# A change to a kernel

A Trainium2 kernel in raw Bass. Each change is traced through the code before it is run; then its result is given, and at the end why.

## The inputs

From the reference program:

~~~python
kernel_name = 'mk_sandwich_d1_jaxref_r8_7ac624'
~~~

The reference program's inputs, by name, type and shape:

~~~text
L0_attn_hidden_states: float32 [4, 256, 512]
L0_attn_Wq: float32 [4096, 512]
L0_attn_Wk_down: float32 [256, 512]
L0_attn_Wv_down: float32 [256, 512]
L0_attn_Wk_up: float32 [1024, 256]
L0_attn_Wv_up: float32 [1024, 256]
L0_attn_Wo: float32 [512, 4096]
L0_ffn_gate_w: float32 [16, 512]
L0_ffn_w_gate_up: float32 [16, 256, 512]
L0_ffn_w_down: float32 [16, 512, 128]
L0_ffn_shared_w_gate_up: float32 [1024, 512]
L0_ffn_shared_w_down: float32 [512, 512]
~~~

## The kernel

This version passes the check below. Parts that the changes do not touch are left out, as marked.

~~~python
from contextlib import ExitStack
import concourse.bass as bass
from concourse import mybir
ALU = mybir.AluOpType
ACT = mybir.ActivationFunctionType
AX_X = mybir.AxisListType.X
F32 = mybir.dt.float32
F32R = mybir.dt.float32r
P = 128
EPS = 1e-5
MASKED = -1e30
B, S, HID = 4, 256, 512
NG, HPG, D = 8, 4, 128
T = B * S
TILES = T // P
CH = HID // P
PAIR = 2 * S
STEPS = 8
NSTEP = NG * STEPS
QT = (slice(0, P), slice(P, 3 * P))
SMAX = 4
NE, INTER, SHARED = 16, 128, 512
NX = NE + SHARED // INTER
HALF = 512
UNITS = 2 * NX
def build_program(nc, x, w_lat, w_q, w_o, w_kv, w_gate, w_gu, w_dn, out):
# ... lines 27 to 29 left out
    with top:
        def sem(name):
            return top.enter_context(nc.semaphore(name))
        def allocate(stack):
            return lambda name, shape, dt=F32: stack.enter_context(nc.sbuf_tensor(name, shape, dt))
        psS = top.enter_context(nc.psum_tensor("psS", [P, 2, 512], F32))
        psT = top.enter_context(nc.psum_tensor("psT", [P, 2, 512], F32))
        psO = top.enter_context(nc.psum_tensor("psO", [P, 512], F32))
        psQ = top.enter_context(nc.psum_tensor("psQ", [P, 512], F32))
        psW = top.enter_context(nc.psum_tensor("psW", [P, 512], F32))
        psKV = top.enter_context(nc.psum_tensor("psKV", [P, 512], F32))
        bank_gate = [psS[:, 0, :], psS[:, 1, :]]
        bank_up = [psT[:, 0, :], psT[:, 1, :]]
        bank_down = [psO[:], psQ[:], psW[:], psKV[:]]
        bank_turn = [psS[:, t % 2, :] for t in range(TILES)]
        bank_turn += [psQ[:], psKV[:], psQ[:], psKV[:], psT[:, 1, :], psQ[:], psKV[:], psW[:]]
        bank_first_up = psS[:, 1, :]
        bank_last_tile = psT[:, 0, :]
        bank_logits = psT[:, 0, :]
        bank_lat = [psT[:, 0, :], psT[:, 1, :], psO[:]]
        sb = allocate(top)
        ident = sb("ident", [P, P])
        mask = sb("mask", [P, 3 * P])
        zero = sb("zero", [P, 1])
        waiter = sb("waiter", [P, 4])
        xT_hi = sb("xT_hi", [P, CH, T], F32R)
        xT_lo = sb("xT_lo", [P, CH, T], F32R)
# ... lines 57 to 62 left out
        rstd = sb("rstd", [P, TILES])
        shift = sb("shift", [P, TILES])
# ... lines 65 to 71 left out
        x_in = sa("x_in", [P, TILES, HID])
        wl_raw = sa("wl_raw", [P, CH, HID])
        wl_hi = sa("wl_hi", [P, CH, HID], F32R)
        wl_lo = sa("wl_lo", [P, CH, HID], F32R)
# ... lines 76 to 81 left out
        def pair_of(name, shape, dt=F32R):
            return sa(f"{name}_hi", shape, dt), sa(f"{name}_lo", shape, dt)
# ... lines 84 to 115 left out
        def cut_weights(j):
            gu_hi[j] = sf(f"gu_hi{j}", [P, CH, 256], F32R)
            gu_lo[j] = sf(f"gu_lo{j}", [P, CH, 256], F32R)
            dn_hi[j] = sf(f"dn_hi{j}", [P, HID], F32R)
            dn_lo[j] = sf(f"dn_lo{j}", [P, HID], F32R)
# ... lines 121 to 131 left out
        first = sf("first", [P, TILES, NE])
# ... lines 133 to 145 left out
        wl_landed = sem("wl_landed")
# ... lines 147 to 156 left out
        bn_done = sem("bn_done")
        aggr_done = sem("aggr_done")
        veps_done = sem("veps_done")
        rstd_done = sem("rstd_done")
        shift_done = sem("shift_done")
        normed = sem("normed")
        x1_added_pool = sem("x1_added_pool")
        x1_added_dve = sem("x1_added_dve")
        turn_mm = sem("turn_mm")
        xT_hi_done = sem("xT_hi_done")
        xT_lo_done = sem("xT_lo_done")
        wl_hi_done = sem("wl_hi_done")
        wl_lo_done = sem("wl_lo_done")
        lat_mm = sem("lat_mm")
        lat_even_done = sem("lat_even_done")
        lat_odd_done = sem("lat_odd_done")
        lat_k_hi_done = sem("lat_k_hi_done")
        lat_k_lo_done = sem("lat_k_lo_done")
        wk_hi_done = sem("wk_hi_done")
        wk_cut = sem("wk_cut")
# ... lines 177 to 180 left out
        score_mm = sem("score_mm")
# ... lines 182 to 199 left out
        w_added = sem("w_added")
# ... lines 201 to 206 left out
        router_step = sem("router_step")
# ... lines 208 to 211 left out
        g_mm = sem("g_mm")
        u_mm = sem("u_mm")
        silu_done = sem("silu_done")
        hid_done = sem("hid_done")
# ... lines 216 to 221 left out
        y_added_pool = sem("y_added_pool")
        def fp(t):
            return t.bitcast(F32)
        def wait(eng, s, value):
            if not (isinstance(value, int) and value <= 0):
                eng.wait_ge(s, value)
        order = [("x", p) for p in range(4)]
        order += [("a", 0), ("b", 0), ("a", 1), ("b", 1), ("a", 2), ("a", 3), ("b", 2), ("b", 3)]
        order += [("y", p) for p in range(4)]
        nth = {what: i for i, what in enumerate(order)}
        def groups(eng, body):
            body(0, True, False)
            with eng.Fori(1, NG - 1) as g:
                body(g, False, False)
            body(NG - 1, False, True)
        block = top.enter_context(nc.Block())
        @block.sync
        def _(sp):
            for i in range(4):
                sp.dma_start(x_in[:, 2 * i:2 * i + 2, :], x_tiles[:, 2 * i:2 * i + 2, :]).then_inc(x_in_landed[i], 16)
                if i == 1:
                    sp.dma_start(wl_raw[:], w_lat.rearrange("p (c n) -> p c n", c=CH)).then_inc(wl_landed, 16)
            def pieces(g, first, last):
                if first:
# ... lines 246 to 285 left out
        def _(pool):
            nc.gpsimd.memset(ident[:], 0.0).then_inc(const_step, 1)
            nc.gpsimd.memset(neg_half[:], -0.5).then_inc(const_step, 1)
            nc.gpsimd.memset(zero[:], 0.0).then_inc(const_step, 1)
            pool.wait_ge(const_step, 3)
            nc.gpsimd.affine_select(out=ident[:], in_=ident[:], compare_op=ALU.not_equal, fill=1.0, base=0,
                                    pattern=[[-1, P]], channel_multiplier=1).then_inc(consts_ready, 1)
            def scale_and_shift(what):
                i, t = nth[what], 2 * what[1]
                pool.wait_ge(veps_done, 2 * i + 2)
                nc.gpsimd.tensor_tensor(rstd[:, t:t + 2], veps[:, t:t + 2], neg_half[:], ALU.pow).then_inc(rstd_done, 1)
                pool.wait_ge(rstd_done, i + 1)
                nc.gpsimd.tensor_tensor(shift[:, t:t + 2], neg_mean[:, t:t + 2], rstd[:, t:t + 2],
                                        ALU.mult).then_inc(shift_done, 1)
            for p in range(4):
                scale_and_shift(("x", p))
            def round_to(dst, src):
                z = zero[:]
                for n in src.shape[2:]:
                    z = z.rearrange("p (a b) -> p a b", b=1) if len(z.shape) < len(src.shape) else z
                return nc.gpsimd.tensor_tensor(dst, src, z.to_broadcast(list(src.shape)), ALU.add)
            def cut_queries(g, h, first):
                if not first:
                    wait(pool, q_mm, 8 * g + h - 3)
                wait(pool, raw_landed[2 * (h % 2)], 32 * g + 16 * (h // 2) + 16)
                src = raw[:, 2 * (h % 2), :].rearrange("p (c d) -> p c d", c=CH)
                round_to(wq_hi[:, h], src).then_inc(wq_hi_done, 1)
                wait(pool, wq_hi_done, 4 * g + h + 1)
                nc.gpsimd.tensor_tensor(wq_lo[:, h], src, fp(wq_hi[:, h]), ALU.subtract).then_inc(wq_cut, 1)
            def cut_keys(g, first):
                wait(pool, wkv_landed, 16 * g + 16)
                if not first:
                    wait(pool, kv_mm, 4 * g)
                round_to(wk_hi[:], wkv[:, 0]).then_inc(wk_hi_done, 1)
                wait(pool, wk_hi_done, g + 1)
                nc.gpsimd.tensor_tensor(wk_lo[:], wkv[:, 0], fp(wk_hi[:]), ALU.subtract).then_inc(wk_cut, 1)
            def cut_outputs(g, h, first):
                if first:
                    pool.wait_ge(lat_mm, 8)
                elif h == 0:
                    wait(pool, w_mm, 8 * g - 8)
                wait(pool, raw_landed[2 * (h % 2) + 1], 32 * g + 16 * (h // 2) + 16)
                src = raw[:, 2 * (h % 2) + 1, :]
                slot = g % 2
                round_to(wo_hi[:, slot, h], src).then_inc(wo_hi_done, 1)
                wait(pool, wo_hi_done, 4 * g + h + 1)
                nc.gpsimd.tensor_tensor(wo_lo[:, slot, h], src, fp(wo_hi[:, slot, h]),
                                        ALU.subtract).then_inc(wo_cut, 1)
            def cut(g, first, last):
# ... lines 335 to 342 left out
                cut_keys(0, True)
                nc.gpsimd.memset(mask[:], 0.0).then_inc(const_step, 1)
                pool.wait_ge(const_step, 4)
                for at in (0, 2 * P):
                    nc.gpsimd.affine_select(out=mask[:, at:at + P], in_=mask[:, at:at + P], compare_op=ALU.is_ge,
                                            fill=MASKED, base=0, pattern=[[-1, P]],
                                            channel_multiplier=1).then_inc(consts_ready, 1)
                for h in range(1, HPG):
                    cut_queries(0, h, True)
                nc.gpsimd.memset(acc[:, TILES - 2:, :], 0.0).then_inc(acc_zeroed, 1)
                for h in range(HPG):
                    cut_outputs(0, h, True)
            groups(pool, cut)
            def residual(p):
                pool.wait_ge(x1_landed[p], 16)
                for k in range(2):
                    t = 2 * p + k
                    pool.wait_ge(normed, 2 * nth["a", p] + k + 1)
                    nc.gpsimd.tensor_tensor(x1[:, t, :], x1[:, t, :], acc[:, t, :], ALU.add).then_inc(x1_added_pool, 1)
            def cut_gate_up(i, j, first):
                e = 2 * i + j
                wait(pool, gu_landed[j], 16 * i + 16)
                if not first:
                    wait(pool, u_mm, 2 * e - 2)
                round_to(gu_hi[j][:], gu_raw[j][:]).then_inc(gu_hi_done, 1)
                wait(pool, gu_hi_done, e + 1)
                nc.gpsimd.tensor_tensor(gu_lo[j][:], gu_raw[j][:], fp(gu_hi[j][:]), ALU.subtract).then_inc(gu_cut, 1)
            def cut_down(i, j, first):
                e = 2 * i + j
                wait(pool, dn_landed[j], 16 * i + 16)
                if not first:
                    wait(pool, d_mm, 8 * e - 8)
                round_to(dn_hi[j][:], dn_raw[j][:]).then_inc(dn_hi_done, 1)
                wait(pool, dn_hi_done, e + 1)
                nc.gpsimd.tensor_tensor(dn_lo[j][:], dn_raw[j][:], fp(dn_hi[j][:]), ALU.subtract).then_inc(dn_cut, 1)
            scale_and_shift(("a", 0))
            residual(0)
            scale_and_shift(("b", 0))
            pool.wait_ge(o_mm, NSTEP - 4)
            cut_gate_up(0, 0, True)
            scale_and_shift(("a", 1))
            residual(1)
            pool.wait_ge(gate_landed, 16)
            round_to(w_g_cut[:, :, 0, :], w_g[:]).then_inc(gate_hi_done, 1)
            pool.wait_ge(gate_hi_done, 1)
            nc.gpsimd.tensor_tensor(w_g_cut[:, :, 1, :], w_g[:], fp(w_g_cut[:, :, 0, :]),
                                    ALU.subtract).then_inc(gate_cut, 1)
            scale_and_shift(("b", 1))
            scale_and_shift(("a", 2))
            cut_down(0, 0, True)
            for what in (("a", 3), ("b", 2), ("b", 3)):
                scale_and_shift(what)
            pool.wait_ge(score_mm, 2 * NSTEP)
            cut_gate_up(0, 1, True)
            cut_down(0, 1, True)
            with pool.Fori(1, NX // 2) as pair:
                for j in range(2):
                    cut_gate_up(pair, j, False)
                    cut_down(pair, j, False)
            for p in range(4):
                scale_and_shift(("y", p))
                for t in ((), (0, 1, 2, 3), (), ())[p]:
                    pool.wait_ge(normed, 2 * nth["y", 0] + t + 1)
                    nc.gpsimd.tensor_tensor(acc2[:, t, :], acc2[:, t, :], x1[:, t, :],
                                            ALU.add).then_inc(y_added_pool, 1)
        @block.tensor
        def _(pe):
            def three(dst, hi_l, lo_l, hi_r, lo_r, start, stop):
                nc.tensor.matmul(dst, hi_l, hi_r, start=start, stop=False)
                nc.tensor.matmul(dst, hi_l, lo_r, start=False, stop=False)
                return nc.tensor.matmul(dst, lo_l, hi_r, start=False, stop=stop)
            def turn(i, src):
                for c in range(CH):
                    mm = nc.tensor.transpose(bank_turn[i][:, c * P:(c + 1) * P], src[:, c * P:(c + 1) * P], ident[:])
                mm.then_inc(turn_mm, 1)
            pe.wait_ge(consts_ready, 1)
            for t in range(4):
                pe.wait_ge(normed, t + 1)
                wait(pe, xT_lo_done, t - 1)
                turn(t, x_in[:, t, :])
            def latents(j):
                half, hp = j // 4, j % 4
                pe.wait_ge(xT_lo_done, 4 * half + 4)
                wait(pe, lat_even_done, 4 * (j - 2))
                wait(pe, lat_odd_done, 4 * (j - 2))
                rows = slice(hp * P, (hp + 1) * P)
                cols = slice(half * PAIR, (half + 1) * PAIR)
                for c in range(CH):
                    if j == 0:
                        pe.wait_ge(wl_lo_done, c + 1)
                    mm = three(bank_lat[j % 3], wl_hi[:, c, rows], wl_lo[:, c, rows],
                               xT_hi[:, c, cols], xT_lo[:, c, cols], c == 0, c == CH - 1)
                mm.then_inc(lat_mm, 1)
            for j in range(4):
                latents(j)
                t = 4 + j
                pe.wait_ge(normed, t + 1)
                wait(pe, xT_lo_done, t - 1)
                turn(t, x_in[:, t, :])
            def keys(u, par):
                cols = slice(par * PAIR, (par + 1) * PAIR)
                for c in range(2):
                    mm = three(psKV[:], wk_hi[:, c, :], wk_lo[:, c, :], lat_k_hi[:, c, cols], lat_k_lo[:, c, cols],
                               c == 0, c == 1)
                mm.then_inc(kv_mm, 1)
# ... lines 448 to 454 left out
            def queries(h, par):
                for c in range(CH):
                    mm = three(psQ[:], wq_hi[:, h, c, :], wq_lo[:, h, c, :],
                               xT_hi[:, c, par * PAIR:(par + 1) * PAIR], xT_lo[:, c, par * PAIR:(par + 1) * PAIR],
                               c == 0, c == CH - 1)
                mm.then_inc(q_mm, 1)
# ... lines 461 to 508 left out
            for h in range(HPG):
# ... lines 510 to 520 left out
                if h == 1:
                    scores(0, 0)
            def gate_up_tiles(part, bank, p):
                cols, at = slice(p * 2 * P, (p + 1) * 2 * P), slice(p % 2 * 2 * P, (p % 2 + 1) * 2 * P)
                weights = slice(part * P, (part + 1) * P)
                for c in range(CH):
                    mm = three(bank[:, at], gu_hi[0][:, c, weights], gu_lo[0][:, c, weights],
                               xT_hi[:, c, cols], xT_lo[:, c, cols], c == 0, c == CH - 1)
                return mm
            def turn_x1(t):
                pe.wait_ge(normed, 2 * nth["b", t // 2] + t % 2 + 1)
                bank_read, count = ((q_lo_done, NSTEP), (kv_lo_done, 4 * NG), (xT_lo_done, TILES + 1),
                                    (xT_lo_done, TILES + 2), (pT_lo_done, NSTEP), (xT_lo_done, TILES + 3),
                                    (xT_lo_done, TILES + 4), (w_added, NSTEP))[t]
                pe.wait_ge(bank_read, count)
                turn(TILES + t, xn[:, t % 4, :])
            def steps(g, first, last):
                for l in range(STEPS):
                    n = STEPS * g + l
                    par, s = l // 4, l % 4
# ... lines 541 to 580 left out
            def logits_by_expert(th):
                if th == 0:
                    pe.wait_ge(gate_cut, 1)
                    pe.wait_ge(o_lo_done, NSTEP)
                else:
                    pe.wait_ge(by_expert_done, th)
                cols = slice(th * HALF, (th + 1) * HALF)
                for c in range(CH):
                    weights = w_g_cut[:, c, :, :].rearrange("p a e -> p (a e)")
                    nc.tensor.matmul(psO[0:2 * NE, :], weights, xT_hi[:, c, cols], start=c == 0, stop=False)
                    mm = nc.tensor.matmul(psO[0:2 * NE, :], weights, xT_lo[:, c, cols], start=False, stop=c == CH - 1)
                mm.then_inc(by_expert_mm, 1)
            def logits_by_token(th):
                pe.wait_ge(by_expert_done, th + 1)
                if th == 0:
                    pe.wait_ge(w_added, NSTEP)
                for t in range(4 * th, 4 * th + 4):
                    for part in range(2):
                        mm = nc.tensor.matmul(bank_logits[:, t * NE:(t + 1) * NE], by_expert[:, t * P:(t + 1) * P],
                                              ident[0:2 * NE, part * NE:(part + 1) * NE],
                                              start=part == 0, stop=part == 1)
                mm.then_inc(router_mm, 1)
            def gate(w, e, th, j, first):
                if th == 0:
                    wait(pe, gu_cut, e + 1)
                if not first:
                    wait(pe, silu_done, w - 1)
                cols = slice(th * HALF, (th + 1) * HALF)
                for c in range(CH):
                    mm = three(bank_gate[th], gu_hi[j][:, c, 0:P], gu_lo[j][:, c, 0:P],
                               xT_hi[:, c, cols], xT_lo[:, c, cols], c == 0, c == CH - 1)
                mm.then_inc(g_mm, 1)
            def up(w, th, j, first):
                if not first:
                    wait(pe, hid_done, w - 1)
                cols = slice(th * HALF, (th + 1) * HALF)
                for c in range(CH):
                    mm = three(bank_up[th], gu_hi[j][:, c, P:2 * P], gu_lo[j][:, c, P:2 * P],
                               xT_hi[:, c, cols], xT_lo[:, c, cols], c == 0, c == CH - 1)
                mm.then_inc(u_mm, 1)
            def down(w, e, th, j, first):
                wait(pe, hid_lo_done, w + 1)
                if th == 0:
                    wait(pe, dn_cut, e + 1)
                for i in range(4):
                    if not first:
                        wait(pe, d_added, 4 * w + i - 3)
                    elif w == 0 and i == 0:
                        pe.wait_ge(by_expert_done, 2)
                    at = slice(i * P, (i + 1) * P)
                    three(bank_down[i], hid_hi[th][:, at], hid_lo[th][:, at], dn_hi[j][:], dn_lo[j][:],
                          True, True).then_inc(d_mm, 1)
            pe.wait_ge(xT_lo_done, TILES + 4)
            gate_up_tiles(0, bank_gate[0], 1).then_inc(g_mm, 1)
            gate_up_tiles(1, bank_first_up, 1).then_inc(u_mm, 1)
            logits_by_expert(0)
            logits_by_token(0)
            turn_x1(4)
            turn_x1(5)
            pe.wait_ge(xT_lo_done, TILES + 6)
            pe.wait_ge(hid_done, 1)
            gate_up_tiles(0, bank_gate[1], 2)
            turn_x1(6)
            turn_x1(7)
            gate_up_tiles(1, bank_up[1], 2)
            pe.wait_ge(xT_lo_done, 2 * TILES)
            logits_by_expert(1)
            gate_up_tiles(0, bank_gate[1], 3).then_inc(g_mm, 1)
            logits_by_token(1)
            gate_up_tiles(1, bank_up[1], 3).then_inc(u_mm, 1)
            def pair_units(i, first, last):
                for j in range(2):
                    for th in range(2):
                        w = 4 * i + 2 * j + th
                        if last and w == UNITS - 1:
                            down(w - 1, NX - 1, 0, 1, False)
                        if not (first and w < 2):
                            gate(w, 2 * i + j, th, j, False)
                            if first and w == 2:
                                pe.wait_ge(router_step, 2)
                            up(w, th, j, False)
                        if last and w == UNITS - 1:
                            down(w, NX - 1, 1, 1, False)
                        elif not (first and j == 0 and th == 0):
                            pj, pth = (j, 0) if th == 1 else (1 - j, 1)
                            down(w - 1, 2 * i + j - (1 - th), pth, pj, first and j == 0)
# ... lines 667 to 671 left out
        def _(dve):
            def stats(what, src):
                i, t = nth[what], 2 * what[1]
                for k in range(2):
                    nc.vector.bn_stats(bn[:, t + k, :], src[:, t + k, :]).then_inc(bn_done, 1)
                for k in range(2):
                    dve.wait_ge(bn_done, 2 * i + k + 1)
                    nc.vector.bn_aggr(mean_var[:, t + k, :], bn[:, t + k, :]).then_inc(aggr_done, 1)
                dve.wait_ge(aggr_done, 2 * i + 2)
                nc.vector.tensor_scalar(veps[:, t:t + 2], mean_var[:, t:t + 2, 1], EPS, None,
                                        ALU.add).then_inc(veps_done, 1)
                nc.vector.tensor_scalar(neg_mean[:, t:t + 2], mean_var[:, t:t + 2, 0], -1.0, None,
                                        ALU.mult).then_inc(veps_done, 1)
            def turned(i):
                t = i % TILES
                dve.wait_ge(xT_hi_done, i + 1)
                nc.vector.tensor_tensor(xT_lo[:, :, t * P:(t + 1) * P],
                                        bank_turn[i].rearrange("p (c q) -> p c q", c=CH),
                                        fp(xT_hi[:, :, t * P:(t + 1) * P]), ALU.subtract).then_inc(xT_lo_done, 1)
            def latent_low(c):
                dve.wait_ge(wl_hi_done, c + 1)
                nc.vector.tensor_tensor(wl_lo[:, c, :], wl_raw[:, c, :], fp(wl_hi[:, c, :]),
                                        ALU.subtract).then_inc(wl_lo_done, 1)
            def x_stats(p):
                dve.wait_ge(x_in_landed[p], 16)
                stats(("x", p), x_in)
            x_stats(0)
            x_stats(1)
            turned(0)
            turned(1)
            latent_low(0)
            turned(2)
            turned(3)
            for c in range(1, CH):
                latent_low(c)
            x_stats(2)
            x_stats(3)
            def latents(j, e, copy):
                half, hp = j // 4, j % 4
                src = bank_lat[j % 3][64 * e:64 * e + 64, :].rearrange("p (b t c r) -> p r c b t", b=2, t=32, c=4)
                for r in range(2):
                    for i, part in enumerate((lat_k, lat_v)):
                        dst = part[64 * r:64 * r + 64, :, half * PAIR:(half + 1) * PAIR].rearrange(
                            "p c (b t) -> p c b t", b=2)[:, :, :, (2 * hp + e) * 32:(2 * hp + e) * 32 + 32]
                        copy(dst, src[:, r, 2 * i:2 * i + 2])
            def odd_latents(j):
                dve.wait_ge(lat_mm, j + 1)
                latents(j, 1, lambda d, s: nc.vector.tensor_copy(d, s).then_inc(lat_odd_done, 1))
            def keys_low(half):
                dve.wait_ge(lat_k_hi_done, half + 1)
                cols = slice(half * PAIR, (half + 1) * PAIR)
                nc.vector.tensor_tensor(lat_k_lo[:, :, cols], lat_k[:, :, cols], fp(lat_k_hi[:, :, cols]),
                                        ALU.subtract).then_inc(lat_k_lo_done, 1)
            for j in range(4):
                odd_latents(j)
                turned(4 + j)
            keys_low(0)
            def low_part(count_sem, count, dst_lo, src, dst_hi, done):
                wait(dve, count_sem, count)
                nc.vector.tensor_tensor(dst_lo, src, fp(dst_hi), ALU.subtract).then_inc(done, 1)
            def k_low(count, par):
                low_part(kv_hi_done, count, k_lo[par][:], psKV[:], k_hi[par][:], kv_lo_done)
            def v_low(count, par):
                low_part(kv_hi_done, count, v_lo[par][:].rearrange("p t d -> p (t d)"), psKV[:],
                    v_hi[par][:].rearrange("p t d -> p (t d)"), kv_lo_done)
            def q_low(count, par, h):
                low_part(q_hi_done, count, q_lo[par][:, h], psQ[:].rearrange("p (b t q) -> p b t q", b=2, t=2)[:, :, 1, :],
                    q_hi[par][:, h], q_lo_done)
            def row_max(n, l):
                for j in range(2):
                    wait(dve, score_mm, 2 * n + j + 1)
                    if j == 0:
                        wait(dve, pT_mm, n - 1)
                    nc.vector.memset(waiter[:, 2 * (l % 2) + j:2 * (l % 2) + j + 1], 0.0)
                    for qt, ks in enumerate((slice(0, P), slice(P, 3 * P))):
                        nc.vector.tensor_tensor_reduce(
                            out=s_sb[l % 2][:, j, ks], in0=psS[:, j, ks], in1=mask[:, ks],
                            scale=float(D) ** -0.5, scalar=-3e38, op0=ALU.add, op1=ALU.max,
                            accum_out=smax[:, l % 2, 2 * j + qt:2 * j + qt + 1]).then_inc(score_max, 1)
                wait(dve, score_max, SMAX * n + SMAX)
                nc.vector.tensor_scalar(nmax[:, l % 2, :], smax[:, l % 2, :], -1.0, None,
                                        ALU.mult).then_inc(nmax_done, 1)
            def normalise_probs(n, l):
                wait(dve, exp_done, 4 * n + 4)
                nc.vector.reciprocal(rinv[:, l % 2, :], rsum[:, l % 2, :]).then_inc(rinv_done, 1)
                wait(dve, rinv_done, n + 1)
                for i in range(4):
                    p = s_sb[l % 2][:, i // 2, QT[i % 2]]
                    nc.vector.tensor_scalar(p, p, rinv[:, l % 2, i:i + 1], None, ALU.mult).then_inc(prob_done, 1)
            dve.wait_ge(consts_ready, 3)
            for h in range(HPG):
                q_low(h + 1, 0, h)
                if h < 2:
                    (k_low if h == 0 else v_low)(h + 1, 0)
                odd_latents(4 + h)
                if h == 1:
                    row_max(0, 0)
                if h == 2:
                    normalise_probs(0, 0)
            keys_low(1)
            dve.wait_ge(acc_zeroed, 1)
            def attn_stats(p):
                dve.wait_ge(w_added, NSTEP - 8 + 2 * p + 2)
                stats(("a", p), acc)
            def residual(p):
                dve.wait_ge(x1_landed[p], 16)
                for k in range(2):
                    t = 2 * p + k
                    dve.wait_ge(normed, 2 * nth["a", p] + k + 1)
                    nc.vector.tensor_tensor(x1[:, t, :], x1[:, t, :], acc[:, t, :], ALU.add).then_inc(x1_added_dve, 1)
            def x1_stats(p):
                if p < 2:
                    dve.wait_ge(x1_added_pool, 2 * p + 2)
                else:
                    dve.wait_ge(x1_added_dve, 2 * p - 2)
                stats(("b", p), x1)
            def add_tile(m, lm, bank=None, first=False):
                wait(dve, w_mm, m + 1)
                if first:
                    nc.vector.tensor_copy(acc[:, lm, :], psW[:]).then_inc(w_added, 1)
                    return
                nc.vector.tensor_tensor(acc[:, lm, :], acc[:, lm, :], psW[:] if bank is None else bank,
                                        ALU.add).then_inc(w_added, 1)
            def steps(g, first, last):
                for l in range(STEPS):
                    n = STEPS * g + l
                    par, s = l // 4, l % 4
                    if not (last and l == STEPS - 1):
                        row_max(n + 1, (l + 1) % STEPS)
                    wait(dve, pT_hi_done, n + 1)
                    nc.vector.tensor_tensor(pT_lo[:], psT[:].rearrange("p a b -> p (a b)")[:, 0:768], fp(pT_hi[:]),
                                            ALU.subtract).then_inc(pT_lo_done, 1)
                    if not (last and par == 1):
                        q_low(n + 5, 1 - par, s)
                        if s == 0:
                            k_low(4 * g + 2 * par + 3, 1 - par)
                        if s == 1:
                            v_low(4 * g + 2 * par + 4, 1 - par)
                    if last:
                        if l == 4:
                            attn_stats(0)
                        if l == 5:
                            x1_stats(0)
                        if l == 6:
                            attn_stats(1)
                    if not (last and l == STEPS - 1):
                        normalise_probs(n + 1, (l + 1) % STEPS)
                    if not (first and l < 2):
                        add_tile(n - 2, (l - 2) % STEPS, first=first)
                    if last and l == 7:
                        x1_stats(1)
                    wait(dve, o_hi_done, n + 1)
                    b_in, hp = s // 2, l % 2
                    nc.vector.tensor_tensor(o_lo[:, b_in, 2 * hp:2 * hp + 2, :],
                                            psO[:].rearrange("p (j q) -> p j q", j=2),
                                            fp(o_hi[:, b_in, 2 * hp:2 * hp + 2, :]), ALU.subtract).then_inc(o_lo_done, 1)
                    if last and l == 6:
                        turned(TILES)
                        turned(TILES + 1)
# ... lines 831 to 835 left out
            turned(TILES + 3)
            add_tile(NSTEP - 1, 7, bank_last_tile)
            attn_stats(3)
            x1_stats(2)
            def hidden(w, th, bank):
                wait(dve, silu_done, w + 1)
                wait(dve, u_mm, w + 1)
                nc.vector.tensor_tensor(hid[th][:], silu[th][:], bank, ALU.mult).then_inc(hid_done, 1)
            def hidden_low(w, th):
                wait(dve, hid_hi_done, w + 1)
                nc.vector.tensor_tensor(hid_lo[th][:], hid[th][:], fp(hid_hi[th][:]),
                                        ALU.subtract).then_inc(hid_lo_done, 1)
            hidden(0, 0, bank_first_up)
            residual(3)
# ... lines 850 to 854 left out
            def then(ins):
                done[0] += 1
                ins.then_inc(router_step, 1)
                dve.wait_ge(router_step, done[0])
            def spread(t):
                return t[:].rearrange("p (t a) -> p t a", a=1).to_broadcast([P, TILES, NE])
# ... lines 861 to 863 left out
            then(nc.vector.tensor_tensor(probs[:], logits, spread(top1), ALU.subtract))
            nc.vector.memset(comb[:, NE:NX, :], 1.0).then_inc(router_step, 1)
            done[0] += 1
            for e in range(NE):
# ... lines 868 to 899 left out
            def y_stats(p):
                dve.wait_ge(d_added, 4 * UNITS - 8 + 2 * p + 2)
                stats(("y", p), acc2)
            def pair_units(i, first, last):
                for j in range(2):
                    for th in range(2):
                        w = 4 * i + 2 * j + th
                        if last and w == UNITS - 1:
                            dve.wait_ge(comb_e_done, NX)
                            add_down(w - 1, 0, 1, False)
                            y_stats(0)
                            y_stats(1)
                        if not (first and w == 0):
                            if not (first and w == 1):
                                hidden(w, th, bank_up[th])
                            hidden_low(w, th)
                        if last and w == UNITS - 1:
                            for p in (2, 3):
                                add_down(w, 1, 1, False, range(2 * p - 4, 2 * p - 2))
                                y_stats(p)
                        elif not (first and j == 0 and th == 0):
                            pj, pth = (j, 0) if th == 1 else (1 - j, 1)
                            if pth == 0:
                                wait(dve, comb_e_done, 2 * i + j + 1)
                            add_down(w - 1, pth, pj, first and w <= 2)
                        if th == 0:
                            nc.vector.tensor_copy(comb_e[:, j, :].rearrange("p (a t) -> p a t", a=1),
                                                  comb[:, bass.ds(2 * i + j, 1), :]).then_inc(comb_e_done, 1)
            pair_units(0, True, False)
            with dve.Fori(1, NX // 2 - 1) as i:
                pair_units(i, False, False)
            pair_units(NX // 2 - 1, False, True)
            for t in range(4, TILES):
                dve.wait_ge(normed, 2 * nth["y", 0] + t + 1)
                nc.vector.tensor_tensor(acc2[:, t, :], acc2[:, t, :], x1[:, t, :], ALU.add).then_inc(y_added_dve, 1)
        @block.scalar
        def _(act):
            def copy(dst, src):
                return nc.scalar.activation(dst, src, ACT.Copy)
            def normalise(what, dst, src):
                act.wait_ge(shift_done, nth[what] + 1)
                for k in range(2):
                    t = 2 * what[1] + k
                    nc.scalar.activation(dst[:, t % dst.shape[1], :], src[:, t, :], ACT.Identity,
                                         scale=rstd[:, t:t + 1], bias=shift[:, t:t + 1]).then_inc(normed, 1)
            def turned(i):
                t = i % TILES
                act.wait_ge(turn_mm, i + 1)
                copy(xT_hi[:, :, t * P:(t + 1) * P],
                     bank_turn[i].rearrange("p (c q) -> p c q", c=CH)).then_inc(xT_hi_done, 1)
            def even_latents(j):
                act.wait_ge(lat_mm, j + 1)
                half, hp = j // 4, j % 4
                src = bank_lat[j % 3][0:64, :].rearrange("p (b t c r) -> p r c b t", b=2, t=32, c=4)
                for r in range(2):
                    for i, part in enumerate((lat_k, lat_v)):
                        dst = part[64 * r:64 * r + 64, :, half * PAIR:(half + 1) * PAIR].rearrange(
                            "p c (b t) -> p c b t", b=2)[:, :, :, 2 * hp * 32:2 * hp * 32 + 32]
                        copy(dst, src[:, r, 2 * i:2 * i + 2]).then_inc(lat_even_done, 1)
            def latent_high(c):
                copy(wl_hi[:, c, :], wl_raw[:, c, :]).then_inc(wl_hi_done, 1)
            normalise(("x", 0), x_in, x_in)
            normalise(("x", 1), x_in, x_in)
            turned(0)
            turned(1)
            act.wait_ge(wl_landed, 16)
            latent_high(0)
            turned(2)
            turned(3)
            for c in range(1, CH):
                latent_high(c)
            normalise(("x", 2), x_in, x_in)
            normalise(("x", 3), x_in, x_in)
            def keys_high(half):
                act.wait_ge(lat_even_done, 16 * half + 16)
                act.wait_ge(lat_odd_done, 16 * half + 16)
                cols = slice(half * PAIR, (half + 1) * PAIR)
                copy(lat_k_hi[:, :, cols], lat_k[:, :, cols]).then_inc(lat_k_hi_done, 1)
# ... lines 978 to 981 left out
            def k_high(count, par):
                wait(act, kv_mm, count)
                copy(k_first[par][:], psKV[:].rearrange("p (b t k) -> p b t k", b=2, t=2)[:, :, 0, :])
                copy(k_hi[par][:], psKV[:]).then_inc(kv_hi_done, 1)
            def v_high(count, par):
                wait(act, kv_mm, count)
                copy(v_hi[par][:].rearrange("p t d -> p (t d)"), psKV[:]).then_inc(kv_hi_done, 1)
            def q_high(count, par, h):
                wait(act, q_mm, count)
                tiles = psQ[:].rearrange("p (b t q) -> p b t q", b=2, t=2)
                copy(q_first[par][:, h], tiles[:, :, 0, :])
                copy(q_hi[par][:, h], tiles[:, :, 1, :]).then_inc(q_hi_done, 1)
# ... lines 994 to 1007 left out
            def steps(g, first, last):
                for l in range(STEPS):
                    n = STEPS * g + l
                    par, s = l // 4, l % 4
                    wait(act, pT_mm, n + 1)
                    wait(act, o_mm, n)
                    copy(pT_hi[:], psT[:].rearrange("p a b -> p (a b)")[:, 0:768]).then_inc(pT_hi_done, 1)
                    if not (last and l == STEPS - 1):
                        exponentials(n + 1, (l + 1) % STEPS)
                    if not (last and par == 1):
                        q_high(n + 5, 1 - par, s)
                        if s == 0:
                            k_high(4 * g + 2 * par + 3, 1 - par)
                        if s == 1:
                            v_high(4 * g + 2 * par + 4, 1 - par)
                    wait(act, o_mm, n + 1)
                    b_in, hp = s // 2, l % 2
                    if not (first and l < 4):
                        wait(act, w_mm, n - 2 if hp == 0 else n - 3)
                    copy(o_hi[:, b_in, 2 * hp:2 * hp + 2, :],
                         psO[:].rearrange("p (j q) -> p j q", j=2)).then_inc(o_hi_done, 1)
                    if last and l == 4:
                        normalise(("a", 0), acc, acc)
                    if last and l == 5:
                        normalise(("b", 0), xn, x1)
                    if last and l == 6:
                        turned(TILES)
                        turned(TILES + 1)
                        normalise(("a", 1), acc, acc)
                    if last and l == 7:
                        normalise(("b", 1), xn, x1)
            groups(act, steps)
            def by_expert_copy(th):
                act.wait_ge(by_expert_mm, th + 1)
                copy(by_expert[:, th * HALF:(th + 1) * HALF], psO[0:2 * NE, :]).then_inc(by_expert_done, 1)
            def silu_gate(w, th):
                wait(act, g_mm, w + 1)
                wait(act, hid_done, w - 1)
                nc.scalar.activation(silu[th][:], bank_gate[th], ACT.Silu).then_inc(silu_done, 1)
            def hidden_high(w, th):
                wait(act, hid_done, w + 1)
                wait(act, d_mm, 4 * w - 4)
                copy(hid_hi[th][:], hid[th][:]).then_inc(hid_hi_done, 1)
            normalise(("a", 2), acc, acc)
# ... lines 1052 to 1064 left out
            silu_gate(1, 1)
            act.wait_ge(router_step, 2)
            nc.scalar.activation(probs[:], probs[:], ACT.Exp).then_inc(router_exp, 1)
            hidden_high(1, 1)
# ... lines 1069 to 1082 left out
def kernel(L0_attn_hidden_states, L0_attn_Wq, L0_attn_Wk_down, L0_attn_Wv_down, L0_attn_Wk_up, L0_attn_Wv_up,
# ... lines 1084 to 1098 left out
    up = _np.stack([_np.asarray(L0_attn_Wk_up), _np.asarray(L0_attn_Wv_up)]).reshape(2, NG, D, 2, P)
# ... lines 1100 to 1110 left out
    args = [nc.dram_tensor(n, a.shape, _mybir.dt.from_np(a.dtype), kind="ExternalInput").ap()
            for n, a in arrays.items()]
    args.append(nc.dram_tensor("out", (T, HID), _mybir.dt.float32, kind="ExternalOutput").ap())
# ... lines 1114 to 1117 left out
~~~

## The check

Each version is built for the chip and then run in the instruction-level simulator with its race detector on. The run must end, and the outputs must be finite and agree with the reference within bounds. A version can fail by a data race, a semaphore race, a deadlock, NaN or inf, wrong values, a read of memory that it has not written, or a refusal by the build. The simulator fills memory that was never written with NaN and refuses most reads of bytes that still belong to an earlier tile.

## Change 1, to the kernel above

~~~diff
--- before.py
+++ after.py
@@ -41,11 +41,11 @@
         bank_gate = [psS[:, 0, :], psS[:, 1, :]]
         bank_up = [psT[:, 0, :], psT[:, 1, :]]
         bank_down = [psO[:], psQ[:], psW[:], psKV[:]]
-        bank_turn = [psS[:, t % 2, :] for t in range(TILES)]
-        bank_turn += [psQ[:], psKV[:], psQ[:], psKV[:], psT[:, 1, :], psQ[:], psKV[:], psW[:]]
+        bank_turn = [psS[:, 0, :], psS[:, 1, :], psQ[:], psW[:]] + [psS[:, t % 2, :] for t in range(4)]
+        bank_turn += [psQ[:], psKV[:], psQ[:], psKV[:], psT[:, 1, :], psQ[:], psKV[:], psQ[:]]
         bank_first_up = psS[:, 1, :]
         bank_last_tile = psT[:, 0, :]
-        bank_logits = psT[:, 0, :]
+        bank_logits = psW[:]
         bank_lat = [psT[:, 0, :], psT[:, 1, :], psO[:]]
         sb = allocate(top)
         ident = sb("ident", [P, P])
@@ -160,6 +160,7 @@
         rstd_done = sem("rstd_done")
         shift_done = sem("shift_done")
         normed = sem("normed")
+        normed_dve = sem("normed_dve")
         x1_added_pool = sem("x1_added_pool")
         x1_added_dve = sem("x1_added_dve")
         turn_mm = sem("turn_mm")
@@ -167,6 +168,8 @@
         xT_lo_done = sem("xT_lo_done")
         wl_hi_done = sem("wl_hi_done")
         wl_lo_done = sem("wl_lo_done")
+        wl_hi_done_pool = sem("wl_hi_done_pool")
+        wl_cut_pool = sem("wl_cut_pool")
         lat_mm = sem("lat_mm")
         lat_even_done = sem("lat_even_done")
         lat_odd_done = sem("lat_odd_done")
@@ -229,6 +232,9 @@
         order += [("a", 0), ("b", 0), ("a", 1), ("b", 1), ("a", 2), ("a", 3), ("b", 2), ("b", 3)]
         order += [("y", p) for p in range(4)]
         nth = {what: i for i, what in enumerate(order)}
+        def normed_count(what, k):
+            i = nth[what]
+            return i + 1 if i < 2 else 2 * i + k - 1
         def groups(eng, body):
             body(0, True, False)
             with eng.Fori(1, NG - 1) as g:
@@ -297,13 +303,21 @@
                 pool.wait_ge(rstd_done, i + 1)
                 nc.gpsimd.tensor_tensor(shift[:, t:t + 2], neg_mean[:, t:t + 2], rstd[:, t:t + 2],
                                         ALU.mult).then_inc(shift_done, 1)
-            for p in range(4):
-                scale_and_shift(("x", p))
             def round_to(dst, src):
                 z = zero[:]
                 for n in src.shape[2:]:
                     z = z.rearrange("p (a b) -> p a b", b=1) if len(z.shape) < len(src.shape) else z
                 return nc.gpsimd.tensor_tensor(dst, src, z.to_broadcast(list(src.shape)), ALU.add)
+            scale_and_shift(("x", 0))
+            scale_and_shift(("x", 1))
+            pool.wait_ge(wl_landed, 16)
+            for i, c in enumerate((2, 3)):
+                round_to(wl_hi[:, c, :], wl_raw[:, c, :]).then_inc(wl_hi_done_pool, 1)
+                pool.wait_ge(wl_hi_done_pool, i + 1)
+                nc.gpsimd.tensor_tensor(wl_lo[:, c, :], wl_raw[:, c, :], fp(wl_hi[:, c, :]),
+                                        ALU.subtract).then_inc(wl_cut_pool, 1)
+            scale_and_shift(("x", 2))
+            scale_and_shift(("x", 3))
             def cut_queries(g, h, first):
                 if not first:
                     wait(pool, q_mm, 8 * g + h - 3)
@@ -357,13 +371,13 @@
                 pool.wait_ge(x1_landed[p], 16)
                 for k in range(2):
                     t = 2 * p + k
-                    pool.wait_ge(normed, 2 * nth["a", p] + k + 1)
+                    pool.wait_ge(normed, normed_count(("a", p), k))
                     nc.gpsimd.tensor_tensor(x1[:, t, :], x1[:, t, :], acc[:, t, :], ALU.add).then_inc(x1_added_pool, 1)
             def cut_gate_up(i, j, first):
                 e = 2 * i + j
                 wait(pool, gu_landed[j], 16 * i + 16)
                 if not first:
-                    wait(pool, u_mm, 2 * e - 2)
+                    wait(pool, u_mm, 2 * e - 1)
                 round_to(gu_hi[j][:], gu_raw[j][:]).then_inc(gu_hi_done, 1)
                 wait(pool, gu_hi_done, e + 1)
                 nc.gpsimd.tensor_tensor(gu_lo[j][:], gu_raw[j][:], fp(gu_hi[j][:]), ALU.subtract).then_inc(gu_cut, 1)
@@ -389,11 +403,11 @@
                                     ALU.subtract).then_inc(gate_cut, 1)
             scale_and_shift(("b", 1))
             scale_and_shift(("a", 2))
-            cut_down(0, 0, True)
+            pool.wait_ge(score_mm, 2 * NSTEP)
+            cut_gate_up(0, 1, True)
             for what in (("a", 3), ("b", 2), ("b", 3)):
                 scale_and_shift(what)
-            pool.wait_ge(score_mm, 2 * NSTEP)
-            cut_gate_up(0, 1, True)
+            cut_down(0, 0, True)
             cut_down(0, 1, True)
             with pool.Fori(1, NX // 2) as pair:
                 for j in range(2):
@@ -402,7 +416,7 @@
             for p in range(4):
                 scale_and_shift(("y", p))
                 for t in ((), (0, 1, 2, 3), (), ())[p]:
-                    pool.wait_ge(normed, 2 * nth["y", 0] + t + 1)
+                    pool.wait_ge(normed, normed_count(("y", t // 2), t % 2))
                     nc.gpsimd.tensor_tensor(acc2[:, t, :], acc2[:, t, :], x1[:, t, :],
                                             ALU.add).then_inc(y_added_pool, 1)
         @block.tensor
@@ -417,8 +431,7 @@
                 mm.then_inc(turn_mm, 1)
             pe.wait_ge(consts_ready, 1)
             for t in range(4):
-                pe.wait_ge(normed, t + 1)
-                wait(pe, xT_lo_done, t - 1)
+                pe.wait_ge(normed_dve if t % 2 else normed, t // 2 + 1)
                 turn(t, x_in[:, t, :])
             def latents(j):
                 half, hp = j // 4, j % 4
@@ -429,14 +442,14 @@
                 cols = slice(half * PAIR, (half + 1) * PAIR)
                 for c in range(CH):
                     if j == 0:
-                        pe.wait_ge(wl_lo_done, c + 1)
+                        pe.wait_ge(wl_lo_done if c < 2 else wl_cut_pool, c % 2 + 1)
                     mm = three(bank_lat[j % 3], wl_hi[:, c, rows], wl_lo[:, c, rows],
                                xT_hi[:, c, cols], xT_lo[:, c, cols], c == 0, c == CH - 1)
                 mm.then_inc(lat_mm, 1)
             for j in range(4):
                 latents(j)
                 t = 4 + j
-                pe.wait_ge(normed, t + 1)
+                pe.wait_ge(normed, normed_count(("x", t // 2), t % 2))
                 wait(pe, xT_lo_done, t - 1)
                 turn(t, x_in[:, t, :])
             def keys(u, par):
@@ -528,10 +541,10 @@
                                xT_hi[:, c, cols], xT_lo[:, c, cols], c == 0, c == CH - 1)
                 return mm
             def turn_x1(t):
-                pe.wait_ge(normed, 2 * nth["b", t // 2] + t % 2 + 1)
+                pe.wait_ge(normed, normed_count(("b", t // 2), t % 2))
                 bank_read, count = ((q_lo_done, NSTEP), (kv_lo_done, 4 * NG), (xT_lo_done, TILES + 1),
                                     (xT_lo_done, TILES + 2), (pT_lo_done, NSTEP), (xT_lo_done, TILES + 3),
-                                    (xT_lo_done, TILES + 4), (w_added, NSTEP))[t]
+                                    (xT_lo_done, TILES + 4), (xT_lo_done, TILES + 6))[t]
                 pe.wait_ge(bank_read, count)
                 turn(TILES + t, xn[:, t % 4, :])
             def steps(g, first, last):
@@ -627,6 +640,8 @@
                         wait(pe, d_added, 4 * w + i - 3)
                     elif w == 0 and i == 0:
                         pe.wait_ge(by_expert_done, 2)
+                    elif w == 0 and i == 2:
+                        pe.wait_ge(router_step, 2)
                     at = slice(i * P, (i + 1) * P)
                     three(bank_down[i], hid_hi[th][:, at], hid_lo[th][:, at], dn_hi[j][:], dn_lo[j][:],
                           True, True).then_inc(d_mm, 1)
@@ -634,14 +649,16 @@
             gate_up_tiles(0, bank_gate[0], 1).then_inc(g_mm, 1)
             gate_up_tiles(1, bank_first_up, 1).then_inc(u_mm, 1)
             logits_by_expert(0)
+            gate(2, 1, 0, 1, False)
             logits_by_token(0)
             turn_x1(4)
             turn_x1(5)
-            pe.wait_ge(xT_lo_done, TILES + 6)
-            pe.wait_ge(hid_done, 1)
-            gate_up_tiles(0, bank_gate[1], 2)
+            up(2, 0, 1, False)
             turn_x1(6)
             turn_x1(7)
+            pe.wait_ge(hid_done, 1)
+            pe.wait_ge(xT_lo_done, TILES + 6)
+            gate_up_tiles(0, bank_gate[1], 2)
             gate_up_tiles(1, bank_up[1], 2)
             pe.wait_ge(xT_lo_done, 2 * TILES)
             logits_by_expert(1)
@@ -654,10 +671,11 @@
                         w = 4 * i + 2 * j + th
                         if last and w == UNITS - 1:
                             down(w - 1, NX - 1, 0, 1, False)
-                        if not (first and w < 2):
+                        if first and w == 2:
+                            gate(3, 1, 1, 1, False)
+                            up(3, 1, 1, False)
+                        elif not first:
                             gate(w, 2 * i + j, th, j, False)
-                            if first and w == 2:
-                                pe.wait_ge(router_step, 2)
                             up(w, th, j, False)
                         if last and w == UNITS - 1:
                             down(w, NX - 1, 1, 1, False)
@@ -695,15 +713,21 @@
             def x_stats(p):
                 dve.wait_ge(x_in_landed[p], 16)
                 stats(("x", p), x_in)
+            def normalise_second(p):
+                dve.wait_ge(shift_done, p + 1)
+                t = 2 * p + 1
+                nc.vector.tensor_scalar(x_in[:, t, :], x_in[:, t, :], rstd[:, t:t + 1], shift[:, t:t + 1],
+                                        ALU.mult, ALU.add).then_inc(normed_dve, 1)
             x_stats(0)
             x_stats(1)
+            normalise_second(0)
+            normalise_second(1)
             turned(0)
             turned(1)
             latent_low(0)
             turned(2)
             turned(3)
-            for c in range(1, CH):
-                latent_low(c)
+            latent_low(1)
             x_stats(2)
             x_stats(3)
             def latents(j, e, copy):
@@ -768,7 +792,6 @@
                     row_max(0, 0)
                 if h == 2:
                     normalise_probs(0, 0)
-            keys_low(1)
             dve.wait_ge(acc_zeroed, 1)
             def attn_stats(p):
                 dve.wait_ge(w_added, NSTEP - 8 + 2 * p + 2)
@@ -777,7 +800,7 @@
                 dve.wait_ge(x1_landed[p], 16)
                 for k in range(2):
                     t = 2 * p + k
-                    dve.wait_ge(normed, 2 * nth["a", p] + k + 1)
+                    dve.wait_ge(normed, normed_count(("a", p), k))
                     nc.vector.tensor_tensor(x1[:, t, :], x1[:, t, :], acc[:, t, :], ALU.add).then_inc(x1_added_dve, 1)
             def x1_stats(p):
                 if p < 2:
@@ -801,6 +824,8 @@
                     wait(dve, pT_hi_done, n + 1)
                     nc.vector.tensor_tensor(pT_lo[:], psT[:].rearrange("p a b -> p (a b)")[:, 0:768], fp(pT_hi[:]),
                                             ALU.subtract).then_inc(pT_lo_done, 1)
+                    if first and l == 0:
+                        keys_low(1)
                     if not (last and par == 1):
                         q_low(n + 5, 1 - par, s)
                         if s == 0:
@@ -839,7 +864,7 @@
             x1_stats(2)
             def hidden(w, th, bank):
                 wait(dve, silu_done, w + 1)
-                wait(dve, u_mm, w + 1)
+                wait(dve, u_mm, 3 if isinstance(w, int) and w == 1 else w + 1)
                 nc.vector.tensor_tensor(hid[th][:], silu[th][:], bank, ALU.mult).then_inc(hid_done, 1)
             def hidden_low(w, th):
                 wait(dve, hid_hi_done, w + 1)
@@ -930,7 +955,7 @@
                 pair_units(i, False, False)
             pair_units(NX // 2 - 1, False, True)
             for t in range(4, TILES):
-                dve.wait_ge(normed, 2 * nth["y", 0] + t + 1)
+                dve.wait_ge(normed, normed_count(("y", t // 2), t % 2))
                 nc.vector.tensor_tensor(acc2[:, t, :], acc2[:, t, :], x1[:, t, :], ALU.add).then_inc(y_added_dve, 1)
         @block.scalar
         def _(act):
@@ -938,7 +963,7 @@
                 return nc.scalar.activation(dst, src, ACT.Copy)
             def normalise(what, dst, src):
                 act.wait_ge(shift_done, nth[what] + 1)
-                for k in range(2):
+                for k in range(1 if nth[what] < 2 else 2):
                     t = 2 * what[1] + k
                     nc.scalar.activation(dst[:, t % dst.shape[1], :], src[:, t, :], ACT.Identity,
                                          scale=rstd[:, t:t + 1], bias=shift[:, t:t + 1]).then_inc(normed, 1)
@@ -959,15 +984,14 @@
             def latent_high(c):
                 copy(wl_hi[:, c, :], wl_raw[:, c, :]).then_inc(wl_hi_done, 1)
             normalise(("x", 0), x_in, x_in)
+            turned(0)
             normalise(("x", 1), x_in, x_in)
-            turned(0)
             turned(1)
             act.wait_ge(wl_landed, 16)
             latent_high(0)
             turned(2)
             turned(3)
-            for c in range(1, CH):
-                latent_high(c)
+            latent_high(1)
             normalise(("x", 2), x_in, x_in)
             normalise(("x", 3), x_in, x_in)
             def keys_high(half):
@@ -1041,7 +1065,7 @@
                 act.wait_ge(by_expert_mm, th + 1)
                 copy(by_expert[:, th * HALF:(th + 1) * HALF], psO[0:2 * NE, :]).then_inc(by_expert_done, 1)
             def silu_gate(w, th):
-                wait(act, g_mm, w + 1)
+                wait(act, g_mm, 3 if isinstance(w, int) and w == 1 else w + 1)
                 wait(act, hid_done, w - 1)
                 nc.scalar.activation(silu[th][:], bank_gate[th], ACT.Silu).then_inc(silu_done, 1)
             def hidden_high(w, th):
~~~

### Trace

1. The hunks, in order.
   - Banks: `bank_turn[2]`, `[3]` become psQ, psW. Tiles 4..7 use psS 0,1,0,1. `bank_turn[15]` becomes psQ and `bank_logits` becomes psW.
   - New semaphores: `normed_dve`, `wl_hi_done_pool`, `wl_cut_pool`. New helper: `normed_count`.
   - Pool prologue: it cuts `wl` chunks 2 and 3 between scaling x1 and x2.
   - Pool waits: residual and y use `normed_count`, and `cut_gate_up` waits for `2 * e - 1`.
   - Pool order: `cut_gate_up(0, 1)` moves ahead of a3, and `cut_down(0, 0)` moves after b3.
   - PE prologue: new waits for turns 0..3, split `wl` waits, new turn waits.
   - PE middle: last `turn_x1` condition, a router wait in `down`, gate(2) and up(2) hoisted, gate(3)/up(3) issued at w == 2.
   - DVE: `normalise_second`, fewer `latent_low`, `keys_low(1)` moved into step 0, a special u_mm count for w = 1.
   - ACT: one tile for x0 and x1, reordered `turned(0)`, fewer `latent_high`, a special g_mm count for w = 1.

2. Does `normed_count` match the increments? ACT gives one increment each for x0 and x1 (totals 1, 2), then two per item. Item x2 gives 3 and 4, and `2 * i + k - 1` with i=2 gives 3, 4. Item a0 (i=4) gives 7, 8. The last, y3 (i=15, k=1), gives 30, equal to 2 + 14*2. All increments come from ACT. Every printed `normed` wait is converted. SP's later lines are left out.

3. First four turns. PE waits normed 1, normed_dve 1, normed 2, normed_dve 2 for t = 0..3. DVE runs `normalise_second(0)` and `(1)` for tiles 1 and 3 after `shift_done` 1 and 2. Pool increments shift only after waiting on `rstd_done`, so both scalars have landed. Both are fp32 [P,1] operands, legal and of one dtype. The statistics read of x_in is finished, since `bn_done` was waited. The in-place write has identical addresses, so it is not the partial overlap the Trainium skill warns of on VectorE's performance modes.

4. Can the removed `xT_lo_done` wait expose a bank? Tiles 0..3 go to psS0, psS1, psQ, psW, all distinct. `latents(0)` waits xT_lo_done 4, so all are read out before psQ or psW gets another user. Tile 4 (psS0) waits 3, covering tile 0. Tile 5 waits 4, covering tile 1. Tile 6 waits 5, covering tile 4, and tile 7 waits 6, covering tile 5. xT_lo follows xT_hi, so ACT's read is covered too.

5. Is there a cycle in the prologue? ACT `turned(0)` needs turn 0, which needs normed 1 and the identity. Tile 1 needs DVE, which needs shift 1 from Pool. DVE's `turned(0)` comes after shift 2, which needs only x_stats(1). Pool then waits `wl_landed`, issued by SP after the second x_in piece. No cycle.

6. The `wl` split. ACT cuts c=0,1 high and DVE cuts them low with wl_hi_done 1, 2. Pool rounds c=2,3, waits 1 and 2, then subtracts. PE waits `wl_lo_done` 1, 2 and `wl_cut_pool` 1, 2. The source is 2-D, so `src.shape[2:]` is empty and z is [P,1] broadcast, as in `cut_down`. `zero` is ready by const_step 3. All operands are SBUF. A left-out SP wait on `wl_lo_done` 4 cannot be excluded.

7. `keys_low(1)` now follows pT_lo of step 0. It waits lat_k_hi_done 2, and ACT's `keys_high` waits for both halves' copies, so lat_k is complete. The printed consumer chain is `k_low(3, 1)`, kv_hi_done 3, kv_mm 3. That comes later in the same DVE step, so DVE itself does not block it. Could PE need lat_k_lo_done 2 before turning probabilities of step 0? PE's `steps` and the prologue are partly left out. DVE and ACT both put the par-1 key work after pT, which suggests the same on PE.

8. The middle on PE. g_mm order is unit 0 → 1, gate(2) → 2, unit 1 → 3. `silu_gate(1)` waits 3 and `silu_gate(2)` waits 3, both right. u_mm is the same: unit 0, unit 2, unit 1, and `hidden(1)` waits 3. Units 3 and up are back in order: gate(3) gives 4.

9. gate(2) writes psS0: it waits silu_done 1, the reader of unit 0's gate. It waits gu_cut 2 for `gu_hi[1]`. Columns 0:512 are covered by the earlier xT_lo_done 12. up(2) writes psT0: it waits hid_done 1. The previous reader of psT0 is `add_tile` with `bank_last_tile`, closed by `w_added, NSTEP` in `logits_by_token(0)`. Logits no longer live there.

10. Could gate(2) deadlock? Pool reaches `cut_gate_up(0, 1)` after a2 and score_mm 128, neither needing gate(2). silu_done 1 needs g_mm 1, already issued. Where ACT places `silu_gate(0, 0)` is left out. If it sat behind `turned(12)` there would be a cycle, but DVE's `hidden(0, 0)` precedes `residual(3)`, which points to an early place.

11. psW as logits: the last attention reads of psW end by w_added 64, waited. The next writer is `down(0)`, i == 2, which waits router_step 2. The old code released the logits bank at that same count before up(2). The memset on `comb` increments only after step 2 is waited, so 2 is exact. `down(0)` precedes no producer of the router logits, so no cycle follows.

12. Turn 15 in psQ: the prior user is turn 13, xT_lo_done 14 = `TILES + 6`, correct. Turn 14 in psKV follows turn 11, count 12. psT1 (turn 12) is overwritten by `gate_up_tiles(1, bank_up[1], 2)` after count 14. psS1 is overwritten after hid_done 1. Tiles 4 and 5 for p=2 also need 14, waited. `down` into psQ and psKV follows the 16 wait.

13. pair_units on PE, first: w=0 nothing, w=1 down(0), w=2 gate(3), up(3), down(1), w=3 down(2). Next pair, w=4: gate(4), up(4), down(3). Every unit appears once. gate(3) waits silu_done 2 and up(3) waits hid_done 2, matching unit 1's reads.

14. `cut_gate_up` at `2 * e - 1`: e=2 waits 3, exactly unit 1's up, the last user of buffer 0. e=3 waits 5, that is up(4), past unit 3. up(4) needs gu_cut 3, from e=2, already cut. e=19 waits 37: unit 36 needs gu_cut 19 from e=18. `cut_down(18)` between them needs d_mm 136, units up to 33, before unit 36. No cycle. `cut_down(0, 0)` being later delays down(0), which needs dn_cut 1 and blocks none of a3, b2, b3.

15. No fault appears in the printed lines. The riskiest new access is the early up(2) write into psT0, closed by `pe.wait_ge(w_added, NSTEP)`. Next is the reordered u_mm count, closed by `2 * e - 1`. The remaining doubt lies in left-out ACT, PE and SP order, where a hang would be the likely form. The forecast is a pass.

Verdict before the run: it passes the check (chance of passing: 87 in 100).

### Result

The version passed the check.

## Why change 1 passed

A near version failed with a data race:

~~~text
RaceCondition: Single-core race (core 0)
READ(xT_lo) without proper synchronization with prior op WRITE(xT_lo) which is DVE instruction #1441, but this READ is only synchronized with DVE instructions through #1439.
Prior Instruction I-4106 : DVE TensorTensor wait:S[xT_hi_done]>=13 out=[dt.float32r@xT_lo_set+512:[[4096, 128], [1024, 4], [1, 128]]] in=[dt.float32@psT_set+512:[[1024, 128], [1, 512]], dt.float32@xT_hi_set+512:[[4096, 128], [1024, 4], [1, 128]]] op=AluOpType.subtract  update:S[xT_lo_done]++1
[cut]
~~~

From that version to this one:

~~~diff
--- before.py
+++ after.py
@@ -656,7 +656,8 @@
             up(2, 0, 1, False)
             turn_x1(6)
+            turn_x1(7)
             pe.wait_ge(hid_done, 1)
+            pe.wait_ge(xT_lo_done, TILES + 6)
             gate_up_tiles(0, bank_gate[1], 2)
-            turn_x1(7)
             gate_up_tiles(1, bank_up[1], 2)
             pe.wait_ge(xT_lo_done, 2 * TILES)
~~~

The easiest place to break was PE's reordered middle. `gate_up_tiles(0, bank_gate[1], 2)` reads `xT_hi` and `xT_lo` columns 512:768, tiles 4 and 5; DVE's `turned(12)` and `turned(13)` write those of `xT_lo`. `xT_lo_done` must therefore reach 14. Here `turn_x1(7)`, whose table entry is `(xT_lo_done, TILES + 6)`, and the explicit `pe.wait_ge(xT_lo_done, TILES + 6)` both stand before that read. Either gives 14.

The near version had neither ahead of that read. `turn_x1(6)` waits only for `TILES + 4` = 12, `hid_done` 1 says nothing of the later turns, and `turn_x1(7)` with its 14 came after the read. Its message names the write that count 12 leaves out: DVE TensorTensor waiting `xT_hi_done>=13`, output at `xT_lo_set+512`, which is `turned(12)`. The message cuts off the reader; it is likely the first `gate_up_tiles` matmul taking `xT_lo` as its moving operand. The rule comes from the code and the message: a reader must be synchronized with the write it reads, here by a wait for that write's increment or for a later one that covers it.

The output bank psT bank 1, which held turn 12, is also safe: `gate_up_tiles(1, bank_up[1], 2)` overwrites it only after count 14, and `turned(12)` has read it by count 13.

The trace in hindsight. The forecast was right. Step 12 decided it: it found that tiles 4 and 5 for p=2 need 14 and that 14 is waited, exactly what the near version lacks, though only in passing. Steps 9, 11 and 14 closed the early unit 2 work, the logits bank and the reordered count. Steps 6, 7 and 10 leaned on left-out lines: a possible SP wait on `wl_lo_done`, PE's need for `lat_k_lo_done`, and where ACT places `silu_gate(0, 0)`. The pass settles these three for this build in the simulator; it shows nothing about the chip.

To carry over. When a change reorders transposes and matmuls on PE, list for each moved matmul the column tiles it reads and check that a wait ahead of it, explicit or inside an earlier helper, reaches the last writer's count.
